# A change to a kernel

A Trainium2 kernel in Tile for eight cores. Each change is traced through the code before it is run; then its result is given, and at the end why.

## The kernel

This version passes the check below. Parts that the changes do not touch are left out, as marked.

~~~python
import numpy as np
import ml_dtypes
from contextlib import ExitStack
import concourse.bass as bass
import concourse.tile as tile
from concourse import mybir
BF = mybir.dt.bfloat16
F32 = mybir.dt.float32
I32 = mybir.dt.int32
ACT = mybir.ActivationFunctionType
ALU = mybir.AluOpType
AX = mybir.AxisListType
ET = mybir.EngineType
NB, NT, KP, D = 16, 125, 87, 192
H, DH, E, I = 12, 64, 3, 384
HP = H // 2
INNER = H * DH
BS = [4, 4, 4, 4]
NG = len(BS)
OB = [sum(BS[:g]) for g in range(NG)]
MB = max(BS)
PM = 116
def gt(g):
    return BS[g] * KP
def nch(g):
    return -(-gt(g) // PM)
def cn(g):
    return -(-gt(g) // nch(g))
def c0(g, c):
    return min(c * cn(g), gt(g) - cn(g))
EPS = 1e-5
BIG = 1e26
TAB = "exp_and_others"
TAB0 = "natural_log_exp_and_others"
def input_shard_spec():
    return {"x": (("core_a", "core_b", "hbm"), None, None)}
def kernel(tc, ins, outs):
# ... lines 38 to 46 left out
    with ExitStack() as es:
        cp = es.enter_context(tc.sbuf_pool(name="const", bufs=1))
        wk = es.enter_context(tc.sbuf_pool(name="work", bufs=2))
        pp = es.enter_context(tc.psum_pool(name="ps", bufs=8))
        es.enter_context(tc.manual_schedule(engines={ET.PE, ET.Activation, ET.DVE, ET.Pool}))
        TT = nc.vector.tensor_tensor
        STT = nc.vector.scalar_tensor_tensor
        TS = nc.vector.tensor_scalar
        MM = nc.tensor.matmul
        def ps(dtype=F32):
            return pp.tile([128, 512 if dtype == F32 else 1024], dtype, name="bank", tag="bank")
        dma = nc.sync.dma_start
        cb = cp.tile([128, 128 + KP], BF, name="cb")
        tri = cp.tile([128, NT], F32, name="tri")
        x_sb = cp.tile([128, NB, D], BF, name="x_sb")
        gb = cp.tile([128, 3, D], BF, name="gb")
        b0 = cp.tile([128, 1], BF, name="b0")
        xv = x[:, :, :].rearrange("b n d -> n b d")
        def load_x(g):
            dma(out=x_sb[:NT, OB[g]:OB[g] + BS[g], :], in_=xv[:, OB[g]:OB[g] + BS[g], :])
        hb = BS[0] // 2
        dma(out=x_sb[:NT, 0:hb, :], in_=xv[:, 0:hb, :])
        dma(out=x_sb[:NT, hb:BS[0], :], in_=xv[:, hb:BS[0], :])
        dma(out=gb[:, 0, :], in_=ins["L0_tok_gamma"][:].partition_broadcast(128))
        dma(out=gb[:, 1, :], in_=ins["L0_tok_w"][:].partition_broadcast(128))
        dma(out=cb[:, :], in_=cb_d[:, :])
        dma(out=tri[:, :], in_=tri_d[:, :])
        dma(out=gb[:, 2, :], in_=ins["L0_tok_beta"][:].partition_broadcast(128))
        dma(out=b0[:, :], in_=ins["L0_tok_b"][:].partition_broadcast(128))
        load_x(1)
        wqkv = cp.tile([128, 2, 3 * INNER], BF, name="wqkv")
        dma(out=wqkv[:, 0, :], in_=ins["L0_attn_w_qkv"][0:128, :])
        dma(out=wqkv[64:128, 1, :], in_=ins["L0_attn_w_qkv"][128:192, :])
# ... lines 80 to 83 left out
        dma(out=x_sb[NT:NT + 1, :, :], in_=ins["L0_attn_b_out"][:].partition_broadcast(NB).unsqueeze(0))
        wo = cp.tile([128, HP, D], BF, name="wo")
        dma(out=wo[:, :, :], in_=ins["L0_attn_w_out"][:, :].rearrange("(a p) d -> p a d", p=128))
        rw = cp.tile([128, 3, E], BF, name="rw")
        rwd = ins["L0_ffn_router_w"]
        dma(out=rw[:, 0, :], in_=rwd[0:128, :])
        dma(out=rw[0:64, 1, :], in_=rwd[128:192, :])
        dma(out=rw[64:128, 1, :], in_=rwd[0:64, :])
        dma(out=rw[:, 2, :], in_=rwd[64:192, :])
        rb = cp.tile([128, E], BF, name="rb")
        dma(out=rb[:, :], in_=ins["L0_ffn_routing_bias"][:].partition_broadcast(128))
        wgu = cp.tile([128, 2, 2, 4, I], BF, name="wgu")
# ... lines 96 to 102 left out
        wd = cp.tile([128, 4, 3, D], BF, name="wd")
        dma(out=wd[:, 0, :, :], in_=ins["L0_ffn_shared_down"][:, :].rearrange("(a p) d -> p a d", p=128))
        dma(out=wd[:, 1:4, :, :].rearrange("p e a d -> p (e a) d"),
            in_=ins["L0_ffn_routed_down"][:, :, :].rearrange("e (a p) d -> p (e a) d", p=128))
        ones = cp.tile([128, 1], BF, name="ones")
        P = cp.tile([128, NB, 2 * PM + KP], BF, name="P")
        V1 = [cp.tile([128, MB, H, DH + 1], BF, name=f"V{i}") for i in range(2)]
        zz = cp.tile([128, NB, H], F32, name="zz")
        am = cp.tile([128, 4], F32, name="am")
        fl = cp.tile([128, 1], F32, name="fl")
        epst = cp.tile([128, 1], F32, name="epst")
        nc.gpsimd.memset(epst[:, :], EPS)
        mhalf = cp.tile([128, MB], F32, name="mhalf")
        nmr = cp.tile([128, NB], F32, name="nmr")
        nc.gpsimd.memset(mhalf[:, :], -0.5)
        nc.gpsimd.memset(P[96:128, 0:BS[0], PM:PM + KP], 1.0)
        nc.vector.memset(wqkv[0:64, 1, :], 0.0)
        nc.vector.memset(V1[0][:, :, :, DH:], 1.0)
        warm = cp.tile([128, 512], BF, name="warm")
        nc.vector.memset(warm[:, :], 0.0)
        nc.gpsimd.memset(P[96:128, OB[1]:OB[2], PM:PM + KP], 1.0)
        nc.gpsimd.memset(V1[1][:, :, :, DH:], 1.0)
        nc.gpsimd.memset(ones[:, :], 1.0)
        nc.gpsimd.memset(fl[:, :], 0.0)
        nc.gpsimd.memset(P[:, 0:OB[1], PM + KP:], 0.0)
        nc.gpsimd.memset(P[96:128, OB[2]:, PM:PM + KP], 1.0)
        last = range(OB[NG - 1], NB)
        P3 = cp.tile([128, BS[-1], 7 * KP], BF, name="P3")
        def fills():
            nc.gpsimd.memset(P[:, :, 0:PM], 0.0)
            nc.gpsimd.memset(P[:, OB[1]:, PM + KP:], 0.0)
            nc.gpsimd.memset(P3[:, :, 0:3 * KP], 0.0)
            nc.gpsimd.memset(P3[:, :, 4 * KP:], 0.0)
            nc.gpsimd.memset(P3[96:128, :, 3 * KP:4 * KP], 1.0)
            nc.gpsimd.memset(wgu[64:128, 1, :, :, :].bitcast(F32), 0.0)
        nc.scalar.preload_act_table_set(TAB0)
        gw = cp.tile([128, D], F32, name="gw")
        junk = cp.tile([128, 2, D], F32, name="junk")
        bw = cp.tile([128, D], F32, name="bw")
        gj = cp.tile([128, D], F32, name="gj")
        gsum = cp.tile([128, 1], F32, name="gsum")
        bsum = cp.tile([128, 1], F32, name="bsum")
        csum = cp.tile([128, 1], F32, name="csum")
        xn = cp.tile([128, NB, D], BF, name="xn")
        rank = cp.tile([128, NB], F32, name="rank")
        sc = cp.tile([128, NB], F32, name="sc")
        rstd = cp.tile([128, NB], F32, name="rstd")
        mv = cp.tile([128, NB, 2], F32, name="mv")
        G = [dict() for _ in range(NG)]
        MC = max(nch(g) for g in range(NG))
        def rsqrt(o, var, tmp):
            nc.gpsimd.tensor_scalar(out=tmp, in0=var, scalar1=EPS, scalar2=None, op0=ALU.add)
            nc.gpsimd.tensor_tensor(out=o, in0=tmp, in1=mhalf[:o.shape[0], 0:o.shape[1]], op=ALU.pow)
        ticks = [0]
        due = {}
        def defer(d, f):
            due.setdefault(ticks[0] + d, []).append(f)
        def run(fs):
            for f in fs:
                ticks[0] += 1
                for q in due.pop(ticks[0], []):
                    q()
                f()
        def chain(fs, first=1, per=1):
            for i, f in enumerate(fs):
                defer(first + i // per, f)
        def flush():
            while due:
                ticks[0] += 1
                for q in due.pop(ticks[0], []):
                    q()
        def sel_a(g, per=1):
# ... lines 175 to 178 left out
            dot = wk.tile([128, MB], F32, name="dot")
            st = wk.tile([128, MB, 6], F32, name="st")
            t = wk.tile([128, 6, MB], F32, name="tsm")
            ib = wk.tile([128, MB], I32, name="ib")
            s3 = wk.tile([128, 3, MB], BF, name="s3")
# ... lines 184 to 186 left out
            def bn(i):
                nc.vector.bn_stats(out=st[:n, i, :], in_=x_sb[:n, bs[i], :])
            def ag(i):
                nc.vector.bn_aggr(out=mv[:n, bs[i], :], in_=st[:n, i, :])
            def dt(i):
                STT(out=junk[:n, i % 2], in0=x_sb[:n, bs[i], :], scalar=1.0, in1=gw[:n], op0=ALU.mult, op1=ALU.mult,
                    accum_out=dot[:n, i:i + 1])
            def acts():
                nc.scalar.activation(out=v, in_=var, func=ACT.Ln, bias=epst[:n, 0:1])
                nc.scalar.activation(out=y, in_=v, func=ACT.Exp, scale=-0.5)
            def sq():
                TT(out=y2, in0=y, in1=y, op=ALU.mult)
            def vy():
                STT(out=a, in0=var, scalar=EPS, in1=y2, op0=ALU.add, op1=ALU.mult)
            def wf():
                TS(out=a, in0=a, scalar1=-0.5, scalar2=1.5, op0=ALU.mult, op1=ALU.add)
            def yw():
                TT(out=y, in0=y, in1=a, op=ALU.mult)
            def shift():
                TS(out=ib[:n, 0:nb], in0=v.bitcast(I32), scalar1=1, scalar2=None, op0=ALU.arith_shift_right)
            def magic():
                TS(out=y.bitcast(I32), in0=ib[:n, 0:nb], scalar1=-1, scalar2=0x5f375a86, op0=ALU.mult, op1=ALU.add)
            def ve():
                TS(out=v, in0=var, scalar1=EPS, scalar2=None, op0=ALU.add)
            def cen():
                STT(out=u, in0=mean, scalar=gsum[:n, 0:1], in1=dot[:n, 0:nb], op0=ALU.mult, op1=ALU.add)
            def uy():
                TT(out=u, in0=u, in1=y, op=ALU.mult)
            def fin():
                TT(out=r, in0=u, in1=a, op=ALU.mult)
            def rs():
                TT(out=rstd[:n, gs], in0=y, in1=a, op=ALU.mult)
            def nm():
                STT(out=nmr[:n, gs], in0=mean, scalar=-1.0, in1=rstd[:n, gs], op0=ALU.mult, op1=ALU.mult)
            def sc1():
                TS(out=s3[:n, 0, 0:nb], in0=r, scalar1=csum[:n, 0:1], scalar2=None, op0=ALU.add)
                TS(out=sc[:n, gs], in0=r, scalar1=csum[:n, 0:1], scalar2=None, op0=ALU.add)
            def sc2():
                TT(out=s3[:n, 1, 0:nb], in0=sc[:n, gs], in1=s3[:n, 0, 0:nb], op=ALU.subtract)
                TT(out=v, in0=sc[:n, gs], in1=s3[:n, 0, 0:nb], op=ALU.subtract)
            def sc3():
                TT(out=s3[:n, 2, 0:nb], in0=v, in1=s3[:n, 1, 0:nb], op=ALU.subtract)
            def norm():
                for b in bs:
                    if g == 0:
                        nc.scalar.activation(out=xn[:n, b, :], in_=x_sb[:n, b, :], func=ACT.Identity,
                                             scale=rstd[:n, b:b + 1], bias=nmr[:n, b:b + 1])
                    else:
                        nc.gpsimd.tensor_scalar(out=xn[:n, b, :], in0=x_sb[:n, b, :], scalar1=rstd[:n, b:b + 1],
                                                scalar2=nmr[:n, b:b + 1], op0=ALU.mult, op1=ALU.add)
            def weights():
                nc.gpsimd.tensor_tensor(out=gw[:], in0=gb[:, 0, :], in1=gb[:, 1, :], op=ALU.mult)
                nc.gpsimd.tensor_tensor(out=bw[:], in0=gb[:, 2, :], in1=gb[:, 1, :], op=ALU.mult)
            def bias():
                nc.scalar.activation(out=gj[:], in_=gw[:], func=ACT.Copy, scale=-1.0, accum_out=gsum[:])
                nc.scalar.activation(out=gj[:], in_=bw[:], func=ACT.Copy, accum_out=bsum[:])
            def both(*f):
                return lambda: [q() for q in f]
            B = lambda i: (lambda: bn(i))
            A = lambda i: (lambda: ag(i))
            T = lambda i: (lambda: dt(i))
# ... lines 248 to 260 left out
            fs += [both(sq, cen), vy, both(wf, uy), both(rs, fin), nm, both(sc1, norm), sc2, sc3]
            chain(fs, per=per)
        def sel_b(g):
            bs = range(OB[g], OB[g] + BS[g])
            n = NT
            s3 = G[g]["s3"]
            if g == 0:
                sr = [ps() for _ in bs]
                row = lambda i: sr[i][:n, 0:n]
            else:
                sr = [ps() for _ in range(-(-BS[g] // 4))]
                row = lambda i: sr[i // 4][:n, (i % 4) * n:(i % 4 + 1) * n]
            for i, b in enumerate(bs):
                for k in range(3):
                    MM(row(i), lhsT=s3[:n, k, i:i + 1].to_broadcast([n, n]), rhs=ident[:n, :n], start=(k == 0), stop=(k == 2))
            jk = wk.tile([128, 2, NT], BF, name="jk")
            def rk(b, i):
                STT(out=jk[:n, i % 2], in0=row(i), scalar=sc[:n, b:b + 1], in1=tri[:n],
                    op0=ALU.subtract, op1=ALU.is_gt, accum_out=rank[:n, b:b + 1])
            def oh(b):
                TS(out=P[:n, b, PM:PM + KP], in0=iota[:n], scalar1=rank[:n, b:b + 1], scalar2=None, op0=ALU.is_equal)
                if g == NG - 1:
                    nc.gpsimd.tensor_copy(out=P3[:n, b - OB[g], 3 * KP:4 * KP], in_=P[:n, b, PM:PM + KP])
            for i, b in enumerate(bs):
                rk(b, i)
                if i > 0:
                    oh(b - 1)
            oh(bs[-1])
        def sel_c(g):
            n = NT
            T = gt(g)
            G[g]["xnT"] = xnT = wk.tile([128, 2, MB * KP], BF, name="xnT")
            for k in range(2):
                gx = ps()
                for i in range(BS[g]):
                    b = OB[g] + i
                    MM(gx[:, i * KP:(i + 1) * KP], lhsT=xn[:n, b, k * 64:k * 64 + 128], rhs=P[:n, b, PM:PM + KP],
                       start=True, stop=True)
                if k == 0 or g > 0:
                    nc.scalar.copy(out=xnT[:, k, 0:T], in_=gx[:, 0:T])
                else:
                    nc.vector.tensor_copy(out=xnT[:, k, 0:T], in_=gx[:, 0:T])
        def alloc_qkv(g):
            G[g]["qT"] = wk.tile([128, HP, MB * KP], BF, name="qT")
            G[g]["kT"] = wk.tile([128, HP, MB * KP], BF, name="kT")
            G[g]["oT"] = wk.tile([128, HP, MB * KP], BF, name="oT", bufs=3)
        def qk_unit(g, p):
            xnT = G[g]["xnT"]
            T = gt(g)
            for j in range(2):
                t = ps()
                e0 = j * INNER + p * 128
                for k in range(2):
                    MM(t[:, 0:T], lhsT=wqkv[:, k, e0:e0 + 128], rhs=xnT[:, k, 0:T], start=(k == 0), stop=(k == 1))
                if j == 0:
                    nc.scalar.copy(out=G[g]["qT"][:, p, 0:T], in_=t[:, 0:T])
                else:
                    (nc.scalar.copy if p % 2 else nc.vector.tensor_copy)(out=G[g]["kT"][:, p, 0:T], in_=t[:, 0:T])
        def v_unit(g, b):
            xnT = G[g]["xnT"]
            bs = slice(b * KP, (b + 1) * KP)
            for j in range(2):
                t = ps()
                e0 = 2 * INNER + j * 384
                for k in range(2):
                    MM(t[:KP, 0:384], lhsT=xnT[:, k, bs], rhs=wqkv[:, k, e0:e0 + 384], start=(k == 0), stop=(k == 1))
                nc.scalar.copy(out=V1[g % 2][:KP, b, j * 6:(j + 1) * 6, 0:DH],
                               in_=t[:KP, 0:384].rearrange("p (h d) -> p h d", h=6))
        def qkv_units(g):
            alloc_qkv(g)
            return [lambda p=p: qk_unit(g, p) for p in range(HP)] + [lambda b=b: v_unit(g, b) for b in range(BS[g])]
        def at_r(g, u, mx=False):
# ... lines 333 to 336 left out
            def scores(T, a, bb, start):
                for j in range(3):
                    for par in range(2):
                        r = slice(par * 64, par * 64 + 64)
                        MM(T[par][:KP, j * KP:(j + 1) * KP], lhsT=a[r, hf * 3 + j, bs], rhs=bb[r, hf * 3 + j, bs],
                           start=start, stop=True, skip_group_check=not start)
            if mx:
                S = [ps(), ps()]
                scores(S, qT, kT, True)
                nm = wk.tile([128, 2, 3], BF, name="nm", bufs=1)
# ... lines 347 to 349 left out
            T = [ps(), ps()]
# ... lines 351 to 356 left out
            at = wk.tile([128, 2, w], BF, name="at", bufs=4)
# ... lines 358 to 360 left out
        def at_c(g, u):
            at = G[g]["at", u]
            b, hf = divmod(u, 2)
            O = ps()
            for j in range(3):
                for par in range(2):
                    i = 2 * j + par
                    MM(O[:KP, i * (DH + 1):(i + 1) * (DH + 1)], lhsT=at[:KP, par, j * KP:(j + 1) * KP],
                       rhs=V1[g % 2][:KP, b, hf * 6 + i, :], start=True, stop=True)
            if hf == 0:
                G[g]["o", b] = wk.tile([128, H, DH], BF, name="o", bufs=3)
            Ov = O[:KP, 0:6 * (DH + 1)].rearrange("p (h d) -> p h d", h=6)
            hs = slice(hf * 6, hf * 6 + 6)
            z = zz[:KP, OB[g] + b, hs]
            nc.vector.reciprocal(out=z, in_=Ov[:, :, DH])
            ob = G[g]["o", b]
            defer(1, lambda: TT(out=ob[:KP, hs, :], in0=Ov[:, :, 0:DH], in1=z.unsqueeze(2).to_broadcast([KP, 6, DH]), op=ALU.mult))
        def at_x(g, b):
            o = G[g]["o", b]
            tp = ps(BF)
            for p in range(HP):
                nc.tensor.transpose(tp[:, p * 88:p * 88 + KP], in_=o[:KP, 2 * p:2 * p + 2, :].rearrange("p h d -> p (h d)"),
                                    identity=ident[:KP, :KP])
            nc.scalar.copy(out=G[g]["oT"][:, :, b * KP:(b + 1) * KP], in_=tp[:, 0:HP * 88].rearrange("p (a n) -> p a n", a=HP)[:, :, 0:KP])
        def alloc_ffn(g):
            G[g]["h"] = wk.tile([128, MC, D], F32, name="h", bufs=3)
            G[g]["hn"] = wk.tile([128, MC, 2 * D], BF, name="hn")
            G[g]["hnT"] = wk.tile([128, 3, MB * KP], BF, name="hnT")
            G[g]["lp"] = None
        def wout(g, c):
            n = cn(g)
            hp = ps()
            hs = hp[:n, 0:D]
            if g == NG - 1:
                bl = list(range(BS[g]))
                pl = lambda b: P3[:NT + 1, b, 3 * KP - b * KP + c:3 * KP - b * KP + c + nch(g) * (n - 1) + 1:nch(g)]
                ol = lambda p: G[g]["oT"][:, p, c:c + nch(g) * (n - 1) + 1:nch(g)]
            else:
                t0 = c0(g, c)
                bl = list(range(t0 // KP, (t0 + n - 1) // KP + 1))
                pl = lambda b: P[:NT + 1, OB[g] + b, PM + t0 - b * KP:PM + t0 - b * KP + n]
                ol = lambda p: G[g]["oT"][:, p, t0:t0 + n]
            for i, b in enumerate(bl):
                MM(hs, lhsT=pl(b), rhs=x_sb[:NT + 1, OB[g] + b, :], start=(i == 0), stop=False)
            for p in range(HP):
                MM(hs, lhsT=ol(p), rhs=wo[:, p, :], start=False, stop=(p == HP - 1))
            st = wk.tile([128, 6], F32, name="st2")
            nc.vector.bn_stats(out=st[:n, :], in_=hs)
            nc.scalar.copy(out=G[g]["h"][:n, c, :], in_=hs)
            m2 = wk.tile([128, 4], F32, name="m2", bufs=3)
            def stat():
                nc.vector.bn_aggr(out=m2[:n, 0:2], in_=st[:n, :])
                rsqrt(m2[:n, 2:3], m2[:n, 1:2], m2[:n, 3:4])
                if g == NG - 1:
                    nc.gpsimd.tensor_scalar(out=m2[:n, 3:4], in0=m2[:n, 0:1], scalar1=m2[:n, 2:3], scalar2=-1.0,
                                            op0=ALU.mult, op1=ALU.mult)
            G[g]["m2", c] = m2
            if g == NG - 1:
                chain([stat, lambda: ln_a(g, c), lambda: ln_b(g, c)])
            else:
                chain([stat, lambda: None, lambda: None, lambda: ln_a(g, c), lambda: ln_b(g, c)])
        def ln_a(g, c):
            n = cn(g)
            h, m2 = G[g]["h"], G[g]["m2", c]
            hf = wk.tile([128, D], F32, name="hf", bufs=3)
            outs2 = [hf[:n, :], G[g]["hn"][:n, c, 0:D]]
            if g == NG - 1:
                nc.scalar.activation(out=outs2.pop(0), in_=h[:n, c, :], func=ACT.Identity, scale=m2[:n, 2:3], bias=m2[:n, 3:4])
            for o in outs2:
                TS(out=o, in0=h[:n, c, :], scalar1=m2[:n, 0:1], scalar2=m2[:n, 2:3], op0=ALU.subtract, op1=ALU.mult)
            G[g]["hf", c] = hf
        def ln_b(g, c):
            n = cn(g)
            hn, hf = G[g]["hn"], G[g]["hf", c]
            (nc.vector if g == NG - 1 else nc.gpsimd).tensor_tensor(out=hn[:n, c, D:], in0=hf[:n], in1=hn[:n, c, 0:D], op=ALU.subtract)
        def tr(g, c):
            n = cn(g)
            hn, hnT = G[g]["hn"], G[g]["hnT"]
            tp = ps(BF)
            for k in range(3):
                nc.tensor.transpose(tp[:, k * PM:k * PM + n], in_=hn[:n, c, k * 128:(k + 1) * 128], identity=ident[:n, :n])
            nc.scalar.copy(out=hnT[:, :, c0(g, c):c0(g, c) + n], in_=tp[:, 0:3 * PM].rearrange("p (k n) -> p k n", k=3)[:, :, 0:n])
        def router(g):
            n = cn(g)
            NCH = nch(g)
            hnT = G[g]["hnT"]
            lp = ps()
            for c in range(NCH):
                for k in range(3):
                    MM(lp[:n, c * E:(c + 1) * E], lhsT=hnT[:, k, c0(g, c):c0(g, c) + n], rhs=rw[:, k, :],
                       start=(k == 0), stop=(k == 2))
            r = wk.tile([128, 4, MC, E], F32, name="r")[:, :, 0:NCH, :]
            m = wk.tile([128, 2, MC, 1], F32, name="m")[:, :, 0:NCH, :]
            TT(out=r[:n, 0], in0=lp[:n, 0:NCH * E].rearrange("p (c e) -> p c e", c=NCH),
               in1=rb[:n].unsqueeze(1).to_broadcast([n, NCH, E]), op=ALU.add)
            nc.scalar.activation(out=r[:n, 1], in_=r[:n, 0], func=ACT.Exp, scale=-1.0)
            G[g]["cw"] = cw = wk.tile([128, MC, E], F32, name="cw")[:, 0:NCH, :]
            kp = r[:n, 2]
            chain([
                lambda: TS(out=r[:n, 1], in0=r[:n, 1], scalar1=1.0, scalar2=None, op0=ALU.add),
                lambda: nc.vector.reciprocal(out=r[:n, 0], in_=r[:n, 1]),
                lambda: nc.vector.tensor_reduce(out=m[:n, 0], in_=r[:n, 0], axis=AX.X, op=ALU.min),
                lambda: TT(out=r[:n, 1], in0=r[:n, 0], in1=m[:n, 0].to_broadcast([n, NCH, E]), op=ALU.not_equal),
                lambda: TT(out=m[:n, 1], in0=r[:n, 1, :, 1:2], in1=r[:n, 1, :, 2:3], op=ALU.mult),
                lambda: (TS(out=kp[:, :, 0:1], in0=m[:n, 1], scalar1=-1.0, scalar2=1.0, op0=ALU.mult, op1=ALU.add),
                         STT(out=kp[:, :, 1:2], in0=m[:n, 1], scalar=1.0, in1=r[:n, 1, :, 2:3], op0=ALU.add, op1=ALU.subtract),
                         nc.vector.tensor_copy(out=kp[:, :, 2:3], in_=r[:n, 1, :, 2:3])),
                lambda: TT(out=r[:n, 1], in0=kp, in1=r[:n, 0], op=ALU.mult),
                lambda: nc.vector.tensor_reduce(out=m[:n, 0], in_=r[:n, 1], axis=AX.X, op=ALU.add),
                lambda: nc.vector.reciprocal(out=m[:n, 1], in_=m[:n, 0]),
                lambda: TS(out=r[:n, 3], in0=r[:n, 1], scalar1=0.5, scalar2=None, op0=ALU.mult),
                lambda: TT(out=cw[:n], in0=r[:n, 3], in1=m[:n, 1].to_broadcast([n, NCH, E]), op=ALU.mult)])
        def gu_units(g):
            G[g]["hT"] = hT = wk.tile([128, 4, 3, MB * KP], BF, name="hT")
            T = gt(g)
            hnT = G[g]["hnT"]
            def unit(e, it):
                q = []
                for j in range(2):
                    q.append(ps())
                    for k in range(2):
                        MM(q[j][:, 0:T], lhsT=wgu[:, k, j, e, it * 128:(it + 1) * 128], rhs=hnT[:, k, 0:T],
                           start=(k == 0), stop=(k == 1))
                th = wk.tile([128, MB * KP], F32, name="th", bufs=3)
                sg = wk.tile([128, MB * KP], BF, name="sg", bufs=3)
                nc.scalar.activation(out=th[:, 0:T], in_=q[0][:, 0:T], func=ACT.Tanh, scale=0.5)
                if g == NG - 1:
                    pool = 2 if it == 0 and e < 3 else 1
                else:
                    pool = (0, 2, 1)[it] if e == 3 else (0, 2, 2)[it]
                if pool:
                    us = wk.tile([128, MB * KP], BF, name="us", bufs=3)
                    nc.scalar.copy(out=us[:, 0:T], in_=q[1][:, 0:T])
                def fin():
                    if pool == 2:
                        nc.gpsimd.tensor_tensor(out=hT[:, e, it, 0:T], in0=us[:, 0:T], in1=sg[:, 0:T], op=ALU.mult)
                    elif pool:
                        TT(out=hT[:, e, it, 0:T], in0=us[:, 0:T], in1=sg[:, 0:T], op=ALU.mult)
                    else:
                        TT(out=hT[:, e, it, 0:T], in0=q[1][:, 0:T], in1=sg[:, 0:T], op=ALU.mult)
                defer(1, lambda: STT(out=sg[:, 0:T], in0=th[:, 0:T], scalar=1.0, in1=q[0][:, 0:T], op0=ALU.add, op1=ALU.mult))
                defer(2, fin)
            return [lambda e=e, it=it: unit(e, it) for e in range(4) for it in range(3)]
        def dn_units(g):
            hT, h, cw = G[g]["hT"], G[g]["h"], G[g]["cw"]
            n = cn(g)
            y = wk.tile([128, MC, D + 2], BF, name="y")
            def unit(c):
                dn = [ps(), ps()]
                for e in range(4):
                    for it in range(3):
                        MM(dn[e // 2][:n, (e % 2) * D:(e % 2 + 1) * D], lhsT=hT[:, e, it, c0(g, c):c0(g, c) + n],
                           rhs=wd[:, e, it, :], start=(it == 0), stop=(it == 2))
                a = wk.tile([128, D], F32, name="a", bufs=4)
                def acc(e):
                    STT(out=(y[:n, c, 0:D] if e == 3 else a[:n]), in0=dn[e // 2][:n, (e % 2) * D:(e % 2 + 1) * D],
                        scalar=(cw[:n, c, e - 1:e] if e else 0.5), in1=(a[:n] if e else h[:n, c, :]),
                        op0=ALU.mult, op1=ALU.add)
                if g == NG - 2:
                    nc.scalar.activation(out=a[:n], in_=dn[0][:n, 0:D], func=ACT.Copy, scale=0.5)
                    defer(1, lambda: nc.gpsimd.tensor_tensor(out=a[:n], in0=a[:n], in1=h[:n, c, :], op=ALU.add))
                    for e in range(1, 4):
                        defer(e + 1, lambda e=e: acc(e))
                    return
                acc(0)
                for e in range(1, 4):
                    defer(e, lambda e=e: acc(e))
            us = [lambda c=c: unit(c) for c in range(nch(g))]
            return us + [lambda: defer(5, lambda: send(g, y))]
        ov = out[:, :, :].rearrange("b k d -> (b k) d").rearrange("(r t) d -> t r d", r=8)
        def store(g, c, ev):
            s = c * cn(g) - c0(g, c)
            t0 = OB[g] * KP + c0(g, c)
            dma(out=ov[t0 + s:t0 + cn(g)], in_=ev[s:cn(g), :, 0:D])
        def send(g, y):
            ev = [wk.tile([128, 8, D + 2], BF, name=f"ev{c}") for c in range(nch(g))]
            es2 = ExitStack()
            cc = es2.enter_context(tc.collective(replica_groups=[list(range(8))],
                                                 shared_outs=[e[:cn(g), :, 0:D] for e in ev], sems=1))
            (recv,) = cc.sems
            inc = 0
            for c in range(nch(g)):
                inc += cc.remote_dma_broadcast_einops(ev[c][:cn(g), :, 0:D], y[:cn(g), c, 0:D], remote_sem=recv,
                                                      repeat="R p f -> S p R f")
            def rest():
                cc.wait_inc(recv, inc, acquire=[e[:cn(g), :, 0:D] for e in ev])
                es2.close()
                for c in range(nch(g)):
                    store(g, c, ev[c])
            defer(8, rest)
        def finish(g):
            hT, h = G[g]["hT"], G[g]["h"]
            n, k = cn(g), nch(g)
            w = k * D + 2
            y = wk.tile([128, k * D + 2], BF, name="yl", bufs=1)
            ev = G[g]["ev"] = cp.tile([128, 8, k * D + 2], BF, name="evl")
            a = [wk.tile([128, D], F32, name=f"al{c}", bufs=1) for c in range(k)]
            es2 = ExitStack()
            cc = []
            def flag():
                zf = zz[:KP].rearrange("p b h -> p (b h)")
                nc.vector.tensor_reduce(out=am[:KP, 0:1], in_=zf, axis=AX.X, op=ALU.max)
                nc.vector.tensor_reduce(out=am[:KP, 1:2], in_=zf, axis=AX.X, op=ALU.min)
                chain([lambda: (TS(out=am[:KP, 2:3], in0=am[:KP, 0:1], scalar1=BIG, scalar2=None, op0=ALU.is_lt),
                                TS(out=am[:KP, 3:4], in0=am[:KP, 1:2], scalar1=1.0 / BIG, scalar2=None, op0=ALU.is_gt)),
                       lambda: TT(out=am[:KP, 2:3], in0=am[:KP, 2:3], in1=am[:KP, 3:4], op=ALU.mult),
                       lambda: TS(out=fl[:KP], in0=am[:KP, 2:3], scalar1=-1.0, scalar2=1.0, op0=ALU.mult, op1=ALU.add),
                       lambda: nc.vector.tensor_copy(out=y[:PM, k * D:], in_=fl[:PM].to_broadcast([PM, 2]))])
            op = {}
            def down(e, c, its=(0, 1, 2)):
                dn = op[e, c] = op[e, c] if (e, c) in op else ps()
                for it in its:
                    MM(dn[:n, 0:D], lhsT=hT[:, e, it, c0(g, c):c0(g, c) + n], rhs=wd[:, e, it, :], start=(it == 0), stop=(it == 2))
                if its[-1] < 2:
                    return
                if e < 2:
                    t = wk.tile([128, D], F32, name="td", bufs=4)
                    nc.scalar.activation(out=t[:n], in_=dn[:n, 0:D], func=ACT.Copy, scale=G[g]["cw"][:n, c, 0:1] if e else 0.5)
                    defer(1, lambda: nc.gpsimd.tensor_tensor(out=a[c][:n], in0=t[:n], in1=(a[c][:n] if e else h[:n, c, :]), op=ALU.add))
                    return
                STT(out=(y[:n, c * D:(c + 1) * D] if e == 3 else a[c][:n]), in0=dn[:n, 0:D],
                    scalar=G[g]["cw"][:n, c, e - 1:e], in1=a[c][:n], op0=ALU.mult, op1=ALU.add)
            def enter():
                cc.append(es2.enter_context(tc.collective(replica_groups=[list(range(8))], shared_outs=[ev[:n]], sems=1)))
            def send():
                inc = cc[0].remote_dma_broadcast_einops(ev[:n], y[:n, :], remote_sem=cc[0].sems[0], repeat="R p f -> S p R f")
                cc[0].wait_inc(cc[0].sems[0], inc, acquire=[ev[:n]])
                es2.close()
                t0 = OB[g] * KP
                dma(out=out[:, :, :].rearrange("b k d -> (b k) d").rearrange("(r t) d -> r t d", r=8)[:, t0:t0 + gt(g), :]
                    .rearrange("r (p c) d -> p r (c d)", c=k), in_=ev[:n, :, 0:k * D])
            dn = [[lambda e=e, c=c: down(e, c) for c in range(k)] for e in range(3)]
            dn.append([lambda c=c, its=its: down(3, c, its) for its in ((0, 1), (2,)) for c in range(k)])
            return flag, enter, send, dn
        def att(g, mx=False):
            nu = 2 * BS[g]
            def step(u):
                if u % 2 == 1 and u >= 3:
                    at_x(g, u // 2 - 1)
                if u == 6 and g < NG - 1:
                    wout(g, 0)
                at_c(g, u)
                if u + 2 < nu:
                    at_r(g, u + 2, mx)
            return [lambda u=u: step(u) for u in range(nu)]
        def post(g):
            ws = [lambda c=c: wout(g, c) for c in range(0 if g == NG - 1 else 1, nch(g))]
            return [lambda: at_x(g, BS[g] - 1)] + ws + [lambda c=c: tr(g, c) for c in range(nch(g))] + ([lambda: router(g)] if g < NG - 1 else [])
        def merge(a, b, ins=(), at=()):
            na, nb = len(a), len(b)
            r = []
            i = k = 0
            for j in range(nb + 1):
                while k < len(ins) and at[k] <= j:
                    r.append(ins[k])
                    k += 1
                while i < na and (2 * i + 1) * nb <= 2 * j * na:
                    r.append(a[i])
                    i += 1
                if j < nb:
                    r.append(b[j])
            return r + a[i:] + list(ins[k:])
# ... lines 623 to 629 left out
        run([lambda: sel_a(1, 2)] + q0[:7] + [lambda: None, lambda: sel_b(1)] + q0[7:] + [lambda: sel_c(1), fills])
        nop = lambda: None
        run([lambda: at_r(0, 0), lambda: at_r(0, 1)])
        gu = dn = []
        L = [[], [1, 2, 4, 5, 7, 9, 11], [1, 2, 4, 5, 7, 9, 11], [1, 2, 3, 4, 5, 6, 7]]
        for g in range(NG):
            alloc_ffn(g)
            pre = [lambda: sel_a(g + 2, 2 if g == 0 else 1)] if g + 2 < NG else []
            sel = [lambda: sel_b(g + 2), lambda: sel_c(g + 2)] if g + 2 < NG else []
            qk = qkv_units(g + 1) if g + 1 < NG else []
            if g + 1 == NG - 1:
                vs = qk[7:]
                qk = qk[:7]
            elif g == NG - 1:
                qk = vs
            gu = gu_units(g - 1) if g > 0 else []
            late = []
            if g == NG - 1:
                gu, late = gu[:8], gu[8:]
            if g == 0:
                Q = qk[:8] + sel[:1] + qk[8:] + [nop] + sel[1:]
            else:
                Q = dn[:1] + qk[:1] + dn[1:2] + qk[1:2] + dn[2:] + qk[2:] + gu[:6] + sel[:1] + gu[6:10] + sel[1:] + gu[10:]
            nxt = [lambda: at_r(g + 1, 0), lambda: at_r(g + 1, 1)] if g + 1 < NG else []
            run(pre + merge(att(g), Q, post(g - 1) if g > 0 else (), L[g]) + nxt)
            dn = dn_units(g - 1) if 0 < g < NG - 1 else []
        gl = NG - 1
        dl = dn_units(gl - 1)
        run(merge([], late + dl, post(gl), [1, 3, 4, 4, 5, 6, 7]))
        gu = gu_units(NG - 1)
        flag, enter, send_last, dn = finish(NG - 1)
        seq = gu[0:2] + [lambda: router(NG - 1)] + gu[2:6] + dn[0][0:2] + gu[6:7] + [flag] + dn[0][2:] + gu[7:8]
        seq += dn[1][0:1] + gu[8:9] + dn[1][1:] + [enter] + gu[9:11] + dn[2][0:1] + gu[11:12] + dn[2][1:] + dn[3] + [send_last]
        run(seq)
        flush()
        bp = ps()
        MM(bp[:1, 0:8], lhsT=ones[:cn(NG - 1), 0:1], rhs=G[NG - 1]["ev"][:cn(NG - 1), :, gt(NG - 1) // cn(NG - 1) * D:gt(NG - 1) // cn(NG - 1) * D + 1].rearrange("p r o -> p (r o)"),
           start=True, stop=True)
        bad = cp.tile([1, 1], mybir.dt.int32, name="bad")
        nbf = cp.tile([1, 1], F32, name="nbf")
        nc.vector.tensor_reduce(out=nbf[:], in_=bp[:1, 0:8], axis=AX.X, op=ALU.add)
        nc.vector.tensor_copy(out=bad[:], in_=nbf[:])
        nbad = nc.values_load(bad[:1, :1], min_val=0, max_val=8 * 128)
        def fb_att(g):
            alloc_ffn(g)
            return [lambda: at_r(g, 0, True), lambda: at_r(g, 1, True)] + att(g, True) + [nop, nop] + sum([[f, nop, nop] for f in post(g) + ([lambda: router(g)] if g == NG - 1 else [])], [nop] * 6)
        with tc.If(nbad > 0):
            for g in range(NG):
                sel_c(g)
                for stage in (qkv_units, fb_att, gu_units):
                    run(stage(g))
                    flush()
                if g < NG - 1:
                    run(dn_units(g))
                else:
                    flag, enter, send_last, dn = finish(g)
                    run([flag] + [lambda: None] * 5 + [enter] + sum(dn, []) + [send_last])
                flush()
~~~

## The check

Each version is built for the chip and then run in the instruction-level simulator with its race detector on. The run must end, and the outputs must be finite and agree with the reference within bounds. A version can fail by a data race, a semaphore race, a deadlock, NaN or inf, wrong values, a read of memory that it has not written, or a refusal by the build. The simulator fills memory that was never written with NaN and refuses most reads of bytes that still belong to an earlier tile. Tile gives a tile its slot at its first write; tiles of one tag take their slots in the order in which the code first writes them, while other ready work may be reordered; a deadlock over slots is found when the kernel is built.

## Change 1, to the kernel above

~~~diff
--- before.py
+++ after.py
@@ -127,7 +127,7 @@
         nc.gpsimd.memset(P[:, 0:OB[1], PM + KP:], 0.0)
         nc.gpsimd.memset(P[96:128, OB[2]:, PM:PM + KP], 1.0)
         last = range(OB[NG - 1], NB)
-        P3 = cp.tile([128, BS[-1], 7 * KP], BF, name="P3")
+        P3 = cp.tile([128, 3, 7 * KP], BF, name="P3")
         def fills():
             nc.gpsimd.memset(P[:, :, 0:PM], 0.0)
             nc.gpsimd.memset(P[:, OB[1]:, PM + KP:], 0.0)
@@ -279,7 +279,7 @@
                     op0=ALU.subtract, op1=ALU.is_gt, accum_out=rank[:n, b:b + 1])
             def oh(b):
                 TS(out=P[:n, b, PM:PM + KP], in0=iota[:n], scalar1=rank[:n, b:b + 1], scalar2=None, op0=ALU.is_equal)
-                if g == NG - 1:
+                if g == NG - 1 and b - OB[g] < 3:
                     nc.gpsimd.tensor_copy(out=P3[:n, b - OB[g], 3 * KP:4 * KP], in_=P[:n, b, PM:PM + KP])
             for i, b in enumerate(bs):
                 rk(b, i)
@@ -391,10 +391,10 @@
             n = cn(g)
             hp = ps()
             hs = hp[:n, 0:D]
-            if g == NG - 1:
-                bl = list(range(BS[g]))
-                pl = lambda b: P3[:NT + 1, b, 3 * KP - b * KP + c:3 * KP - b * KP + c + nch(g) * (n - 1) + 1:nch(g)]
-                ol = lambda p: G[g]["oT"][:, p, c:c + nch(g) * (n - 1) + 1:nch(g)]
+            if g == NG - 1 and c < 2:
+                bl = list(range((2 * n - 1) // KP + 1))
+                pl = lambda b: P3[:NT + 1, b, 3 * KP - b * KP + c:3 * KP - b * KP + c + 2 * (n - 1) + 1:2]
+                ol = lambda p: G[g]["oT"][:, p, c:c + 2 * (n - 1) + 1:2]
             else:
                 t0 = c0(g, c)
                 bl = list(range(t0 // KP, (t0 + n - 1) // KP + 1))
@@ -407,7 +407,7 @@
             st = wk.tile([128, 6], F32, name="st2")
             nc.vector.bn_stats(out=st[:n, :], in_=hs)
             nc.scalar.copy(out=G[g]["h"][:n, c, :], in_=hs)
-            m2 = wk.tile([128, 4], F32, name="m2", bufs=3)
+            m2 = wk.tile([128, 4], F32, name="m2", bufs=4)
             def stat():
                 nc.vector.bn_aggr(out=m2[:n, 0:2], in_=st[:n, :])
                 rsqrt(m2[:n, 2:3], m2[:n, 1:2], m2[:n, 3:4])
@@ -416,7 +416,8 @@
                                             op0=ALU.mult, op1=ALU.mult)
             G[g]["m2", c] = m2
             if g == NG - 1:
-                chain([stat, lambda: ln_a(g, c), lambda: ln_b(g, c)])
+                stat()
+                chain([lambda: None, lambda: ln_a(g, c), lambda: ln_b(g, c)])
             else:
                 chain([stat, lambda: None, lambda: None, lambda: ln_a(g, c), lambda: ln_b(g, c)])
         def ln_a(g, c):
@@ -469,7 +470,7 @@
                 lambda: nc.vector.tensor_reduce(out=m[:n, 0], in_=r[:n, 1], axis=AX.X, op=ALU.add),
                 lambda: nc.vector.reciprocal(out=m[:n, 1], in_=m[:n, 0]),
                 lambda: TS(out=r[:n, 3], in0=r[:n, 1], scalar1=0.5, scalar2=None, op0=ALU.mult),
-                lambda: TT(out=cw[:n], in0=r[:n, 3], in1=m[:n, 1].to_broadcast([n, NCH, E]), op=ALU.mult)])
+                lambda: TT(out=cw[:n], in0=r[:n, 3], in1=m[:n, 1].to_broadcast([n, NCH, E]), op=ALU.mult)], per=2 if g == NG - 1 else 1)
         def gu_units(g):
             G[g]["hT"] = hT = wk.tile([128, 4, 3, MB * KP], BF, name="hT")
             T = gt(g)
@@ -481,15 +482,15 @@
                     for k in range(2):
                         MM(q[j][:, 0:T], lhsT=wgu[:, k, j, e, it * 128:(it + 1) * 128], rhs=hnT[:, k, 0:T],
                            start=(k == 0), stop=(k == 1))
-                th = wk.tile([128, MB * KP], F32, name="th", bufs=3)
-                sg = wk.tile([128, MB * KP], BF, name="sg", bufs=3)
+                th = wk.tile([128, 4 * PM], F32, name="th", bufs=3)
+                sg = wk.tile([128, 4 * PM], BF, name="sg", bufs=3)
                 nc.scalar.activation(out=th[:, 0:T], in_=q[0][:, 0:T], func=ACT.Tanh, scale=0.5)
                 if g == NG - 1:
                     pool = 2 if it == 0 and e < 3 else 1
                 else:
                     pool = (0, 2, 1)[it] if e == 3 else (0, 2, 2)[it]
                 if pool:
-                    us = wk.tile([128, MB * KP], BF, name="us", bufs=3)
+                    us = wk.tile([128, 4 * PM], BF, name="us", bufs=3)
                     nc.scalar.copy(out=us[:, 0:T], in_=q[1][:, 0:T])
                 def fin():
                     if pool == 2:
@@ -526,7 +527,7 @@
                 for e in range(1, 4):
                     defer(e, lambda e=e: acc(e))
             us = [lambda c=c: unit(c) for c in range(nch(g))]
-            return us + [lambda: defer(5, lambda: send(g, y))]
+            return us + [lambda: defer(4, lambda: send(g, y))]
         ov = out[:, :, :].rearrange("b k d -> (b k) d").rearrange("(r t) d -> t r d", r=8)
         def store(g, c, ev):
             s = c * cn(g) - c0(g, c)
@@ -547,16 +548,56 @@
                 es2.close()
                 for c in range(nch(g)):
                     store(g, c, ev[c])
-            defer(8, rest)
+            defer(7 if g == NG - 2 else 8, rest)
         def finish(g):
-            hT, h = G[g]["hT"], G[g]["h"]
-            n, k = cn(g), nch(g)
-            w = k * D + 2
-            y = wk.tile([128, k * D + 2], BF, name="yl", bufs=1)
-            ev = G[g]["ev"] = cp.tile([128, 8, k * D + 2], BF, name="evl")
-            a = [wk.tile([128, D], F32, name=f"al{c}", bufs=1) for c in range(k)]
-            es2 = ExitStack()
-            cc = []
+            h, hnT = G[g]["h"], G[g]["hnT"]
+            n = cn(g)
+            W = [2 * n, n]
+            hf = wk.tile([128, 4, 3, MB * KP], BF, name="hT")[:, :, :, :].rearrange("p e i t -> p (e i t)")
+            hx = [hf[:, 0:24 * n].rearrange("p (f t) -> p f t", f=12), hf[:, 24 * n:36 * n].rearrange("p (f t) -> p f t", f=12)]
+            ys = [wk.tile([128, 2 * D], BF, name="y0", bufs=1), wk.tile([128, D + 2], BF, name="y1", bufs=1)]
+            ev = [wk.tile([128, 8, 2 * D], BF, name="evl0", bufs=1), wk.tile([128, 8, D + 2], BF, name="evl1", bufs=1)]
+            G[g]["ev"] = ev[1]
+            a = [wk.tile([128, D], F32, name=f"al{c}", bufs=1) for c in range(3)]
+            stacks = [ExitStack(), ExitStack()]
+            cc = {}
+            op = {}
+            ov2 = out[:, :, :].rearrange("b k d -> (b k) d").rearrange("(r t) d -> r t d", r=8)
+            t0 = OB[g] * KP
+            def glu(i, f0, nf, pool):
+                w = W[i]
+                q = [ps(), ps()]
+                for j in range(2):
+                    for m in range(nf):
+                        e, it = divmod(f0 + m, 3)
+                        for k in range(2):
+                            MM(q[j][:, m * w:(m + 1) * w], lhsT=wgu[:, k, j, e, it * 128:(it + 1) * 128],
+                               rhs=hnT[:, k, i * 2 * n:i * 2 * n + w], start=(k == 0), stop=(k == 1))
+                w *= nf
+                th = wk.tile([128, 4 * PM], F32, name="th", bufs=3)[:, 0:w]
+                sg = wk.tile([128, 4 * PM], BF, name="sg", bufs=3)[:, 0:w]
+                us = wk.tile([128, 4 * PM], BF, name="us", bufs=3)[:, 0:w]
+                nc.scalar.activation(out=th, in_=q[0][:, 0:w], func=ACT.Tanh, scale=0.5)
+                nc.scalar.copy(out=us, in_=q[1][:, 0:w])
+                ho = hx[i][:, f0:f0 + nf, :].rearrange("p f w -> p (f w)")
+                defer(1, lambda: STT(out=sg, in0=th, scalar=1.0, in1=q[0][:, 0:w], op0=ALU.add, op1=ALU.mult))
+                defer(2, lambda: (nc.gpsimd if pool else nc.vector).tensor_tensor(out=ho, in0=us, in1=sg, op=ALU.mult))
+            def down(e, c, its=(0, 1, 2), pool=False):
+                dn = op[e, c] = op[e, c] if (e, c) in op else ps()
+                i, cs = (0, slice(c * n, (c + 1) * n)) if c < 2 else (1, slice(0, n))
+                for it in its:
+                    MM(dn[:n, 0:D], lhsT=hx[i][:, 3 * e + it, cs], rhs=wd[:, e, it, :], start=(it == 0), stop=(it == 2))
+                if its[-1] < 2:
+                    return
+                w = G[g]["cw"][:n, c, e - 1:e] if e else 0.5
+                r = a[c][:n] if e else h[:n, c, :]
+                o = a[c][:n] if e < 3 else ys[i][:n, (c % 2) * D:(c % 2 + 1) * D]
+                if pool:
+                    t = wk.tile([128, D], F32, name="td", bufs=2)
+                    nc.scalar.activation(out=t[:n], in_=dn[:n, 0:D], func=ACT.Copy, scale=w)
+                    defer(1, lambda: nc.gpsimd.tensor_tensor(out=o, in0=t[:n], in1=r, op=ALU.add))
+                else:
+                    STT(out=o, in0=dn[:n, 0:D], scalar=w, in1=r, op0=ALU.mult, op1=ALU.add)
             def flag():
                 zf = zz[:KP].rearrange("p b h -> p (b h)")
                 nc.vector.tensor_reduce(out=am[:KP, 0:1], in_=zf, axis=AX.X, op=ALU.max)
@@ -565,33 +606,24 @@
                                 TS(out=am[:KP, 3:4], in0=am[:KP, 1:2], scalar1=1.0 / BIG, scalar2=None, op0=ALU.is_gt)),
                        lambda: TT(out=am[:KP, 2:3], in0=am[:KP, 2:3], in1=am[:KP, 3:4], op=ALU.mult),
                        lambda: TS(out=fl[:KP], in0=am[:KP, 2:3], scalar1=-1.0, scalar2=1.0, op0=ALU.mult, op1=ALU.add),
-                       lambda: nc.vector.tensor_copy(out=y[:PM, k * D:], in_=fl[:PM].to_broadcast([PM, 2]))])
-            op = {}
-            def down(e, c, its=(0, 1, 2)):
-                dn = op[e, c] = op[e, c] if (e, c) in op else ps()
-                for it in its:
-                    MM(dn[:n, 0:D], lhsT=hT[:, e, it, c0(g, c):c0(g, c) + n], rhs=wd[:, e, it, :], start=(it == 0), stop=(it == 2))
-                if its[-1] < 2:
-                    return
-                if e < 2:
-                    t = wk.tile([128, D], F32, name="td", bufs=4)
-                    nc.scalar.activation(out=t[:n], in_=dn[:n, 0:D], func=ACT.Copy, scale=G[g]["cw"][:n, c, 0:1] if e else 0.5)
-                    defer(1, lambda: nc.gpsimd.tensor_tensor(out=a[c][:n], in0=t[:n], in1=(a[c][:n] if e else h[:n, c, :]), op=ALU.add))
-                    return
-                STT(out=(y[:n, c * D:(c + 1) * D] if e == 3 else a[c][:n]), in0=dn[:n, 0:D],
-                    scalar=G[g]["cw"][:n, c, e - 1:e], in1=a[c][:n], op0=ALU.mult, op1=ALU.add)
-            def enter():
-                cc.append(es2.enter_context(tc.collective(replica_groups=[list(range(8))], shared_outs=[ev[:n]], sems=1)))
-            def send():
-                inc = cc[0].remote_dma_broadcast_einops(ev[:n], y[:n, :], remote_sem=cc[0].sems[0], repeat="R p f -> S p R f")
-                cc[0].wait_inc(cc[0].sems[0], inc, acquire=[ev[:n]])
-                es2.close()
-                t0 = OB[g] * KP
-                dma(out=out[:, :, :].rearrange("b k d -> (b k) d").rearrange("(r t) d -> r t d", r=8)[:, t0:t0 + gt(g), :]
-                    .rearrange("r (p c) d -> p r (c d)", c=k), in_=ev[:n, :, 0:k * D])
-            dn = [[lambda e=e, c=c: down(e, c) for c in range(k)] for e in range(3)]
-            dn.append([lambda c=c, its=its: down(3, c, its) for its in ((0, 1), (2,)) for c in range(k)])
-            return flag, enter, send, dn
+                       lambda: nc.vector.tensor_copy(out=ys[1][:PM, D:], in_=fl[:PM].to_broadcast([PM, 2]))])
+            def enter(i):
+                cc[i] = stacks[i].enter_context(tc.collective(replica_groups=[list(range(8))], shared_outs=[ev[i][:n]], sems=1))
+            def send(i):
+                cc[i, 0] = cc[i].remote_dma_broadcast_einops(ev[i][:n], ys[i][:n, :], remote_sem=cc[i].sems[0], repeat="R p f -> S p R f")
+            def recv(i):
+                cc[i].wait_inc(cc[i].sems[0], cc[i, 0], acquire=[ev[i][:n]])
+                stacks[i].close()
+                if i == 0:
+                    dma(out=ov2[:, t0:t0 + 2 * n, :].rearrange("r (p c) d -> p r (c d)", c=2), in_=ev[0][:n, :, :])
+                else:
+                    dma(out=ov2[:, t0 + 2 * n:t0 + 3 * n, :].rearrange("r p d -> p r d"), in_=ev[1][:n, :, 0:D])
+            A = [lambda f=f: glu(0, 2 * f, 2, f in (1, 3)) for f in range(6)]
+            B = [lambda e=e: glu(1, 3 * e, 3, False) for e in range(4)]
+            dA = [[lambda e=e, c=c: down(e, c, pool=(e == 0 or (e == 1 and c == 0))) for c in range(2)] for e in range(4)]
+            dB = [lambda e=e: down(e, 2, pool=e < 2) for e in range(3)]
+            dB += [lambda: down(3, 2, (0, 1)), lambda: down(3, 2, (2,))]
+            return A, B, dA, dB, flag, enter, send, recv
         def att(g, mx=False):
             nu = 2 * BS[g]
             def step(u):
@@ -654,17 +686,19 @@
             run(pre + merge(att(g), Q, post(g - 1) if g > 0 else (), L[g]) + nxt)
             dn = dn_units(g - 1) if 0 < g < NG - 1 else []
         gl = NG - 1
+        R = lambda: router(gl)
+        W = [lambda c=c: wout(gl, c) for c in range(3)]
+        Tr = [lambda c=c: tr(gl, c) for c in range(3)]
+        run(late[:1] + W[:2] + [lambda: at_x(gl, BS[gl] - 1)] + late[1:2] + W[2:] + late[2:3] + Tr[:2] + late[3:])
+        A, B, dA, dB, flag, enter, lsend, recv = finish(gl)
         dl = dn_units(gl - 1)
-        run(merge([], late + dl, post(gl), [1, 3, 4, 4, 5, 6, 7]))
-        gu = gu_units(NG - 1)
-        flag, enter, send_last, dn = finish(NG - 1)
-        seq = gu[0:2] + [lambda: router(NG - 1)] + gu[2:6] + dn[0][0:2] + gu[6:7] + [flag] + dn[0][2:] + gu[7:8]
-        seq += dn[1][0:1] + gu[8:9] + dn[1][1:] + [enter] + gu[9:11] + dn[2][0:1] + gu[11:12] + dn[2][1:] + dn[3] + [send_last]
-        run(seq)
+        run(A[:1] + dl[:1] + A[1:2] + dl[1:2] + Tr[2:] + dl[2:] + [R] + A[2:3] + dA[0] + A[3:4] + [flag] + A[4:5] + dA[1] + A[5:6]
+            + dA[2] + B[:1] + [lambda: enter(0)] + B[1:2] + dA[3] + [lambda: lsend(0)] + B[2:3] + dB[:1] + B[3:] + dB[1:2]
+            + [lambda: recv(0)] + dB[2:4] + [lambda: enter(1)] + dB[4:] + [lambda: lsend(1), lambda: recv(1)])
         flush()
         bp = ps()
-        MM(bp[:1, 0:8], lhsT=ones[:cn(NG - 1), 0:1], rhs=G[NG - 1]["ev"][:cn(NG - 1), :, gt(NG - 1) // cn(NG - 1) * D:gt(NG - 1) // cn(NG - 1) * D + 1].rearrange("p r o -> p (r o)"),
-           start=True, stop=True)
+        n = cn(gl)
+        MM(bp[:1, 0:8], lhsT=ones[:n, 0:1], rhs=G[gl]["ev"][:n, :, D:D + 1].rearrange("p r o -> p (r o)"), start=True, stop=True)
         bad = cp.tile([1, 1], mybir.dt.int32, name="bad")
         nbf = cp.tile([1, 1], F32, name="nbf")
         nc.vector.tensor_reduce(out=nbf[:], in_=bp[:1, 0:8], axis=AX.X, op=ALU.add)
@@ -676,12 +710,15 @@
         with tc.If(nbad > 0):
             for g in range(NG):
                 sel_c(g)
-                for stage in (qkv_units, fb_att, gu_units):
+                for stage in (qkv_units, fb_att):
                     run(stage(g))
                     flush()
                 if g < NG - 1:
+                    run(gu_units(g))
+                    flush()
                     run(dn_units(g))
                 else:
-                    flag, enter, send_last, dn = finish(g)
-                    run([flag] + [lambda: None] * 5 + [enter] + sum(dn, []) + [send_last])
+                    A, B, dA, dB, flag, enter, lsend, recv = finish(g)
+                    run([flag] + A + [nop] * 3 + sum(dA, []) + [nop, lambda: enter(0), lambda: lsend(0), lambda: recv(0)])
+                    run(B + [nop] * 3 + dB + [nop, lambda: enter(1), lambda: lsend(1), lambda: recv(1)])
                 flush()
~~~

### Trace

1. Hunks in order.
 - P3: 4 blocks become 3.
 - `oh`: the P3 copy only for local block below 3.
 - `wout`, g=3: c<2 strides by 2 over P3 and oT; c=2 takes the P path.
 - m2: bufs 3 to 4. `stat()` is immediate for g=3.
 - Router chain: per=2 for g=3.
 - th, sg, us: 348 to 464 columns.
 - Send delay 5 to 4; `rest` delay 8 to 7 for g=2.
 - `finish`: rewritten with glu/down/send/recv in two parts; tags hT, y0, y1, evl0, evl1; td bufs 4 to 2.
 - Final run order, flag matmul slice and fallback follow it.

2. Shapes. gt(3)=348, nch=3, cn=116. For c=0,1 the tokens are c, c+2, ..., c+230. `bl = list(range((2 * n - 1) // KP + 1))` gives 231//87+1=3, so b=0,1,2, exactly the P3 blocks left. The P3 slice for b=0 runs 261+c to 492+c and for b=2 87+c to 318+c, inside 609. Column x of block b means token x-261+87b, so block b's one-hot sits on its own tokens.

3. c=2: t0=232, so b=2 and b=3. For b=2 the P columns are 174..290, for b=3 87..203, inside 319. Are the margins and the bias row written? `fills` zeroes `P[:, :, 0:PM]` and `P[:, OB[1]:, PM + KP:]`; row 125 is 1.0 through `P[96:128, OB[2]:, PM:PM + KP]`, and `oh` overwrites only rows below 125. Each token gets the bias once. Closed.

4. Early wout. `W[:2]` runs before `at_x(gl, 3)`. It reads oT columns up to 231, which is block 2 (174..260). Block 2 is written by `at_x(g, u // 2 - 1)` at u=7, already emitted. c=2 reads columns to 347 and is placed after at_x(3). Closed.

5. Ticks of the first new run: 1 late8, 2 wout0, 3 wout1, 4 at_x, 5 late9, 6 wout2, 7 late10, 8 tr0, 9 tr1, 10 late11. Due functions precede the item of a tick. ln_a/ln_b: c=0 at 4/5, c=1 at 5/6, c=2 at 8/9. tr0 at 8, tr1 at 9 and Tr2 in the next run all follow their ln_b. m2 has 4 slots for at most 3 live tiles here. st2 is consumed at once.

6. Next run, numbered from 1: A0, dl0, A1, dl1, Tr2, dl2, send thunk (7), R (8), A2 (9), dA0 (10, 11), A3 (12), flag (13), A4 (14), dA1 (15, 16), A5 (17), dA2 (18, 19), B0 (20), enter0 (21), B1 (22), dA3 (23, 24), lsend0 (25), B2 (26), dB0 (27), B3 (28), dB1 (29), recv0 (30), dB2 (31), dB3 (32), enter1 (33), dB4 (34), lsend1, recv1.
 Does dl0 read group 2's hT too early? late11's `fin` falls two ticks later, due before dl0. Emitted in time.

7. Does a down read an unwritten hx part? fin is at +2. dA0 wants features 0..2: A1's fin at tick 5, read at 10. dA1 wants 3..5: A2's fin at 11, read at 15. dA2 wants 6..8: A4's fin at 16, read at 18. dA3 wants 9..11: A5's fin at 19, read at 23. B0..B3 finish at 22, 24, 28, 30; dB0..dB3 read at 27, 29, 31, 32. All covered.

8. cw: R is at 8; 11 links with per=2 end at tick 8+1+5=14. The first cw read is dA1 at 15. The order of links is unchanged within a tick.

9. Accumulators a[c]. dA00 queues the GpSimd add for 11, dA01 for 12, dA10 for 16; dA11 (16) reads a[1] after 12, dA20 (18) reads a[0] after 16. dB0's add is at 28, dB1's at 30, dB2 at 31. In the fallback, dB is consecutive: dB1's add is due just before dB2. td with 2 slots: each is read by an add emitted before the second next allocation. Closed.

10. PSUM. A-glu bank: 2*232=464 fp32; B: 3*116=348; both at most 512, the one-bank limit the Trainium skill gives on its PSUM page. Groups in a bank run start to stop one after the other on disjoint columns, so a later clear of bits harms no finished group. Live banks: q[0] until the next tick, q[1] read at once; dl units hold their two until +2 and +4. At tick 3: dl0 two plus A1 two. At tick 6: dl1 one plus dl2 two. dB3's bank waits until dB4. The 8 slots are never all held by readers emitted later.

11. hT slots. finish's tile is the newest of the tag with 2 slots; group 2's is live until dl2, group 1's last read was in the g=3 loop. Size: 36*116=4176=4*3*348, and the split at 24*116=2784 is exact. hnT columns: tr writes c at 116c; glu(0) reads 0..231, glu(1) 232..347. Match.

12. th/sg/us at 464: glu slices `[:, 0:w]`, w=464 or 348, w fixed before the lambdas are called. GpSimd only touches us, sg, hx, td and a, all SBUF, so the rule against PSUM holds.
 Space per partition: +1392+696+696 for th, sg, us, -1218 for P3, -1536 for td, +16 for m2; y and ev sum unchanged (768+388=1156, 6144+3104=9248). Net about +46 bytes before the padding of slots; the whole cannot be totalled with lines left out, and the printed tiles come to roughly 10 KiB under 208 KiB.

13. Sends. Group 2: dl2 at 6, last acc at +4 = 10; thunk at 7 with defer 4 sends at 11, after y is complete. Other groups' last acc is +3, earlier still. In the fallback, the thunk is adjacent: +1+4=5 exceeds +4. `rest` at 18 closes group 2's collective before enter0 at 21; recv0 closes at 30 before enter1 at 33. Every core sends before it waits for the arrivals, so these waits form no cycle across cores.

14. Output. ev[0] is [116, 8, 384] against `"r (p c) d -> p r (c d)", c=2`: token 2p+c, as wout built it. ev[1] stores 232+p. 1044+348=1392 closes the range. The flag sum reads ev[1] column D, received from all cores before recv1 ends. ys[1] rows 0..115 are all filled since PM=116; fl is zeroed first.

15. Fallback: post(3) still routes wout, tr and router; finish is called after a flush. Its A run, nops and downs keep fin before the read. The one-slot tiles' former readers are emitted before the If. New outer names n, W, R, A, B shadow nothing that printed nested code reads as free. The left-out at_r and sel_a lines are untouched by the diff.

16. Weighing: no fault found. The riskiest new access is the early `W[:2]` read of oT and of three-block P3; `bl` ending at block 2 together with at_x(2) at u=7 closes it. Next is the pair of collectives, kept apart by recv0 before enter1. The forecast is a pass, with remaining doubt over the split collective's handling by the builder.

Verdict before the run: it passes the check (chance of passing: 85 in 100).

### Result

The version passed the check.

## Why change 1 passed

A near version read memory that it had not written, or went out of bounds:

~~~text
concourse.bass_interp.WorkerFailure: Worker process crashed during simulation: 1 (exit code 1), 2 (exit code 1), 3 (exit code 1), 4 (exit code 1), 6 (exit code 1), 7 (exit code 1), 8 (exit code 1)
Worker 1 raised RuntimeError: Attempt to read data for sbuf tensor cw_2760 (id: 320) accessed memory that's potentially conflicting with
- cw_1725 (line 458, id: 183)
~~~

From that version to this one:

~~~diff
--- before.py
+++ after.py
@@ -471,5 +471,5 @@
                 lambda: nc.vector.reciprocal(out=m[:n, 1], in_=m[:n, 0]),
                 lambda: TS(out=r[:n, 3], in0=r[:n, 1], scalar1=0.5, scalar2=None, op0=ALU.mult),
-                lambda: TT(out=cw[:n], in0=r[:n, 3], in1=m[:n, 1].to_broadcast([n, NCH, E]), op=ALU.mult)])
+                lambda: TT(out=cw[:n], in0=r[:n, 3], in1=m[:n, 1].to_broadcast([n, NCH, E]), op=ALU.mult)], per=2 if g == NG - 1 else 1)
         def gu_units(g):
             G[g]["hT"] = hT = wk.tile([128, 4, 3, MB * KP], BF, name="hT")
@@ -693,5 +693,5 @@
         A, B, dA, dB, flag, enter, lsend, recv = finish(gl)
         dl = dn_units(gl - 1)
-        run(A[:1] + dl[:1] + A[1:2] + dl[1:2] + Tr[2:] + dl[2:] + A[2:3] + [R] + dA[0] + A[3:4] + [flag] + dA[1] + A[4:6]
+        run(A[:1] + dl[:1] + A[1:2] + dl[1:2] + Tr[2:] + dl[2:] + [R] + A[2:3] + dA[0] + A[3:4] + [flag] + A[4:5] + dA[1] + A[5:6]
             + dA[2] + B[:1] + [lambda: enter(0)] + B[1:2] + dA[3] + [lambda: lsend(0)] + B[2:3] + dB[:1] + B[3:] + dB[1:2]
             + [lambda: recv(0)] + dB[2:4] + [lambda: enter(1)] + dB[4:] + [lambda: lsend(1), lambda: recv(1)])
~~~

The place that decides is the router's weight tile `cw` of the last group. Its final link in `chain` must be emitted before the first `down` with e=1, which reads `cw[:n, c, e - 1:e]`. Here `[R]` stands at tick 8 of the run. Eleven links with `per=2 if g == NG - 1 else 1` fall at ticks 9 to 14, and `dA[1]` begins at 15, so the write precedes the read by one tick.

In the near version A[2] is at 8, R at 9 and `dA[1]` at 14 and 15. One link per tick puts the `cw` write at 20, six ticks after the first read. The message fits: the read of `cw_2760` met bytes of `cw_1725`, likely the tile of two groups earlier in a tag of two slots.

Both edits are needed, by count (not run). `per=2` in the old order ends at 15 against a read at 14; the new order with one link per tick ends at 19 against a read at 15.

The rule is in the code, the check and the message: `run` emits due links by tick, a tile gets its slot at its first write, and the simulator refuses most reads of bytes still belonging to an earlier tile.

The trace in hindsight. The forecast was right. Three steps are false in a detail, and none of them changes the outcome. Step 15 credits `post(3)` with the router: `post` adds it only for `g < NG - 1`, and for the last group `fb_att` appends it. Step 12's list of what GpSimd touches leaves out `h`, which is `in1` of the adds with e=0 and also lies in SBUF. Step 14 has the flags received before recv1 ends: `wait_inc` only declares the count, and it is the flag matmul's read of `ev[1]`, named in `acquire=`, that waits for it. Step 8 decided it: R at 8, links ending at `8+1+5=14`, the first `cw` read at 15; the recount gives eleven links and the same ticks. It did not mention that the margin is a single tick, nor that the order and `per=2` are both required. The recounts of steps 5, 6, 7, 9 and 13 agree with the printed run lists, and step 12's +46 bytes adds up. Its "roughly 10 KiB under 208 KiB" was given without its terms, and some shapes are left out. Step 15 sets the left-out lines aside. The pass settles the doubt about the split collective for the builder and the simulator; a chip is not run.

To carry over. When a deferred chain produces a tile and the work list around it is reordered, count the tick of the chain's last link against the tick of the first reader. Recount both when either the links per tick or the position of the producer or reader changes.
